# A change to a kernel

A Trainium2 kernel in raw Bass. Each change is traced through the code before it is run; then its result is given, and at the end why.

## The inputs

From the reference program:

~~~python
kernel_name = 'mk_cond_resid_d2_seqx_r2_4a87ed'
_drawn_inputs = setup_inputs
def setup_inputs(seed: int=0):
    np.random.seed(seed)
    _w = jnp.asarray
    def _rec_inputs():
        import jax
        import jax.numpy as jnp
        _rk = jax.random.key(seed)
        x = -0.000125 + 0.9999 * jax.random.normal(jax.random.fold_in(_rk, 1), (4, 1024, 512), jnp.float32)
        _lenS = 1024 - jax.random.randint(jax.random.fold_in(_rk, 7), (4,), 0, max(1, 1024 // 4) + 1, jnp.int32)
        _lenS2 = 1024 - jax.random.randint(jax.random.fold_in(_rk, 8), (4,), 0, max(1, 1024 // 4) + 1, jnp.int32)
        cond_1024 = 0.00513981 + 1.0024 * jax.random.normal(jax.random.fold_in(_rk, 11), (4, 512), jnp.float32)
        return (x, cond_1024)
    x, cond_1024 = _rec_inputs()
    def _L0_cond_setup():
        import jax, jax.numpy as jnp
        import numpy as np
        IN_FEATURES = 512
        OUT_FEATURES = 512
        BATCH = 32
        SEQ = 512
        EPS = 1e-08
        key = jax.random.key(seed)
        k1, k2, k3 = jax.random.split(key, 3)
        Efou = jax.random.normal(k1, (BATCH, SEQ, IN_FEATURES), dtype=jnp.float32)
        y = jax.random.normal(k2, (BATCH, IN_FEATURES), dtype=jnp.float32)
        weight = jax.random.normal(k3, (IN_FEATURES, OUT_FEATURES), dtype=jnp.float32)
        return {'Efou': Efou, 'y': y, 'weight': weight}
    _L0_cond_all = _L0_cond_setup()
    _L0_cond_in = {k: v for k, v in _L0_cond_all.items() if k in ('weight',)}
    del _L0_cond_all
    def _L1_cond_setup():
        import jax, jax.numpy as jnp
        import numpy as np
        D, HS, HE, E, K = (512, 1024, 512, 8, 2)
        B, T = (4, 512)
        N_SHARED = 1
        key = jax.random.key(seed)
        ks = jax.random.split(key, 9)
        g = lambda k, shape, s: jax.random.normal(k, shape, jnp.float32) * s
        return {'x': g(ks[0], (B, T, D), 1.0), 't_emb': g(ks[1], (B, D), 1.0), 'router_W': g(ks[2], (2 * D, E), 0.01), 'router_bias': jnp.zeros((E,), jnp.float32), 'w1': g(ks[3], (D, HS), 0.02), 'w3': g(ks[4], (D, HS), 0.02), 'w2': g(ks[5], (HS, D), 0.02), 'W1e': g(ks[6], (E, D, HE), 0.02), 'W2e': g(ks[7], (E, HE, D), 0.02)}
    _L1_cond_all = _L1_cond_setup()
    _L1_cond_in = {k: v for k, v in _L1_cond_all.items() if k in ('router_W', 'router_bias', 'w1', 'w3', 'w2', 'W1e', 'W2e')}
    del _L1_cond_all
    return {'x': x, 'cond_1024': cond_1024, 'L0_cond_weight': _L0_cond_in['weight'], 'L1_cond_router_W': _L1_cond_in['router_W'], 'L1_cond_router_bias': _L1_cond_in['router_bias'], 'L1_cond_w1': _L1_cond_in['w1'], 'L1_cond_w3': _L1_cond_in['w3'], 'L1_cond_w2': _L1_cond_in['w2'], 'L1_cond_W1e': _L1_cond_in['W1e'], 'L1_cond_W2e': _L1_cond_in['W2e']}
def setup_inputs(seed=0):
    import zlib
    import numpy as np
    out = dict(_drawn_inputs(seed))
    spreads = {'L1_cond_router_bias': (0.0, 0.769)}
    factors = {'L1_cond_router_W': 19.985}
    for name, (base, spread) in spreads.items():
        noise = np.random.default_rng([zlib.crc32(name.encode()), seed]).standard_normal(out[name].shape)
        drawn = base * np.exp(spread * noise) if base else spread * noise
        out[name] = jnp.asarray(drawn.astype(out[name].dtype))
    for name, factor in factors.items():
        out[name] = (out[name] * factor).astype(out[name].dtype)
    return out
~~~

## The kernel

This version passes the check below. Parts that the changes do not touch are left out, as marked.

~~~python
import numpy as np
import concourse.bass as bass
from concourse import mybir
from concourse.alu_op_type import AluOpType as ALU
from contextlib import ExitStack
FP32 = mybir.dt.float32
FP32R = mybir.dt.float32r
INT32 = mybir.dt.int32
ACT = mybir.ActivationFunctionType
AX = mybir.AxisListType
P = 128
BATCH, SEQ, D = 4, 1024, 512
TOK = BATCH * SEQ
DC = D // P
HS = 1024
HC = HS // P
HE = 512
E = 8
K = 2
BLK = 512
NBLK = TOK // BLK
SUB = BLK // P
NT = TOK // P
RING = 4
TILES = K * TOK // P + E - 1
PAIR = 2
PADDED = -(-TILES // PAIR) * PAIR
SLOTS = PADDED * P
TURNS = TILES // RING
PADROWS = P
EPS = 1e-8
THIRD = 1.0 / 3.0
PIECE = 1024
HALF = DC * D
EP = E * 2 * HALF // PIECE
WRING = 4
HRING = 2 * WRING
KIB = 1024
C_ID, C_TRI, C_ONE, C_THR, C_REV, C_TIX, C_END = 0, 128, 256, 384, 416, 424, 424 + TILES
def piece_at(n, hc):
    if isinstance(n, int) and n < 2:
        half, m = HC // 2 * n, hc
    elif hc % 2 == 0:
        half, m = HC // 4 * (n + 2), hc // 2
    else:
        return None
    return half * 2 + m, half + m // 2, half + (m + 1) // 2, m % 2
def shared_moe_kernel(nc, xT, w0, condT, router_w, router_b, shared_w, expert_w, consts, tokid, padslots, padrows, out):
    ctx = ExitStack()
    with ctx:
        base = -(-nc.sbuf_base // 128) * 128
        def sb(name, shape, dt, kib):
            return nc.alloc_sbuf_tensor_at(name, [P] + shape, dt, offset=base + int(kib * KIB))
        def sem(name):
            return ctx.enter_context(nc.semaphore(name))
        x1t = sb("x1t", [2, DC, BLK], FP32, 0)
        w13h = sb("w13h", [HC, 2, DC, P], FP32R, 16)
        w13l = sb("w13l", [HC, 2, DC, P], FP32R, 48)
# ... lines 59 to 62 left out
        xin = sb("xin", [2, DC, BLK], FP32, 144)
        we = sb("we", [WRING, 2, 2, 2, DC // 2, D], FP32R, 0)
        ehl = sb("ehl", [2, 2, PIECE], FP32R, 0)
        eraw = sb("eraw", [2, 2, PIECE], FP32, 0)
        xh = sb("xh", [2, DC, BLK], FP32R, 128)
        xl = sb("xl", [2, DC, BLK], FP32R, 112)
        xg = sb("xg", [RING, D], FP32, 144)
        xgth = sb("xgth", [2, DC, P], FP32R, 152)
        xgtl = sb("xgtl", [2, DC, P], FP32R, 156)
        hid = sb("hid", [2, HE], FP32, 128)
        hidth = sb("hidth", [2, DC, P], FP32R, 132)
        hidtl = sb("hidtl", [2, DC, P], FP32R, 136)
        ys = sb("ys", [RING, D], FP32, 176)
        xs = sb("xs", [2, PAIR, D], FP32, 192)
        x1tok = sb("x1tok", [2, SUB, D], FP32, 160)
        w0sq = sb("w0sq", [DC, D], FP32, 160)
        xres = sb("xres", [SUB, D], FP32, 160)
        outst = sb("outst", [SUB, D], FP32, 168)
        condb = sb("condb", [DC, BATCH, P], FP32, 176)
        gh = sb("gh", [2, BLK], FP32R, 176)
        gl = sb("gl", [2, BLK], FP32R, 180)
        w0s = sb("w0s", [DC, D], FP32, 184)
        sil = sb("sil", [2, BLK], FP32, 184)
        gm = sb("gm", [2, BLK], FP32, 188)
        wraw = sb("wraw", [2, 1024], FP32, 192)
        rt = sb("rt", [8, NT * E], FP32, 192)
        at = [200.0]
        def small(name, shape, dt=FP32):
            n = 1
            for s in shape:
                n *= s
            t = sb(name, shape, dt, at[0])
            at[0] += -(-n * 4 // 32) * 32 / KIB
            assert base + at[0] * KIB <= nc.sbuf_usable_end
            return t
        cst = small("cst", [C_END])
        ident, tri, ones = cst[:, C_ID:C_ID + P], cst[:, C_TRI:C_TRI + P], cst[:, C_ONE:C_ONE + P]
        rw = small("rw", [2 * DC, E])
        rb = small("rb", [E])
        cnd = small("cnd", [DC, BATCH])
        mod = small("mod", [DC, BATCH])
        modsq = small("modsq", [DC, BATCH])
        dvar = small("dvar", [DC, BATCH])
        dtmp = small("dtmp", [DC, BATCH])
        dsc = small("dsc", [DC, BATCH])
        rconst = small("rconst", [BATCH, E])
        score = small("score", [NT, E])
        tid = small("tid", [NT], INT32)
        rec = small("rec", [K, NT, 2], INT32)
        sadr = small("sadr", [K, NT], INT32)
        slot = small("slot", [PADDED, 2], INT32)
        turn_of = small("turn_of", [TILES], INT32)
        place_of = small("place_of", [TILES], INT32)
        loads = small("loads", [3, E], INT32)
        o8 = small("o8", [8, E])
        e8 = small("e8", [6, E])
        s32 = small("s32", [8, NT])
        six = [small(f"six{k}", [1], INT32) for k in range(RING)]
        bank = [ctx.enter_context(nc.psum_tensor(f"bank{i}", [P, 512], FP32)) for i in range(8)]
        lin_ps, tok_ps, misc_ps, logit_ps = bank[0:2], bank[2:4], bank[6], bank[7]
        a_ps, b_ps, o_ps = bank[0:2], bank[2:4], bank[4:8]
        rank_ps = bank[0]
        xt_ps, h_ps, ht_ps, y_ps = bank[0:2], bank[2:4], bank[4:6], bank[6:8]
        x1t_d = nc.dram_tensor("x1t_d", [NBLK, P, DC, BLK], FP32)
        x1_d = nc.dram_tensor("x1_d", [TOK + PADROWS, D], FP32)
        xs_d = nc.dram_tensor("xs_d", [SLOTS, D], FP32)
        we_d = nc.dram_tensor("we_d", [EP, P, 2, PIECE], FP32R)
        slots_d = nc.dram_tensor("slots_d", [SLOTS, 2], INT32)
        small_in = sem("small_in")
        cond_in, w0_in = sem("cond_in"), sem("w0_in")
        pads_in = sem("pads_in")
        xin_in = [sem(f"xin_in{j}") for j in range(2)]
        wraw_in = [sem(f"wraw_in{j}") for j in range(2)]
        xh_ready, xl_ready = sem("xh_ready"), sem("xl_ready")
        wmh_ready, wml_ready = sem("wmh_ready"), sem("wml_ready")
        prep = sem("prep")
        misc_done = sem("misc_done")
        root = sem("root")
        lin_done = sem("lin_done")
        x1t_done = sem("x1t_done")
        tok_done = sem("tok_done")
        x1_done = sem("x1_done")
        x1t_out = [sem(f"x1t_out{j}") for j in range(2)]
        x1_out = [sem(f"x1_out{j}") for j in range(2)]
        w_high, w_split = sem("w_high"), sem("w_split")
        logit_done, score_done = sem("logit_done"), sem("score_done")
        ab_done, sil_done = sem("ab_done"), sem("sil_done")
        gm_done = sem("gm_done")
        gh_ready, gl_ready = sem("gh_ready"), sem("gl_ready")
        down_done, o_done = sem("down_done"), sem("o_done")
        xres_in, out_stored = sem("xres_in"), sem("out_stored")
        step = sem("step")
        mask_done, rank_mm, rank_done = sem("mask_done"), sem("rank_mm"), sem("rank_done")
        sadr_done, listed, slots_in, tables_done = sem("sadr_done"), sem("listed"), sem("slots_in"), sem("tables_done")
        er_in = [sem(f"er_in{j}") for j in range(2)]
        eh_ready, el_ready = sem("eh_ready"), sem("el_ready")
        ehl_out = [sem(f"ehl_out{j}") for j in range(2)]
        we_in = [sem(f"we_in{i}") for i in range(HRING)]
        weights_in = sem("weights_in")
        rows_in = [sem(f"rows_in{j}") for j in range(2)]
        staged = [sem(f"staged{j}") for j in range(2)]
        issue = sem("issue")
        ixc = sem("ixc")
        xg_in = [sem(f"xg_in{j}") for j in range(2)]
# ... lines 167 to 170 left out
        added = sem("added")
        block = ctx.enter_context(nc.Block())
        @block.sync
        def _(sp):
            for j in range(2):
                sp.sem_inc(x1t_out[j], 16)
                sp.sem_inc(x1_out[j], 16)
                sp.sem_inc(ehl_out[j], 16)
            sp.dma_start(cnd[:, :, :], condT).then_inc(cond_in, 16)
            sp.dma_start(w0s[:, :, :], w0).then_inc(w0_in, 16)
            sp.dma_start(rw[:, :, :], router_w).then_inc(small_in, 16)
            sp.dma_start(xin[:, 0], xT[0]).then_inc(xin_in[0], 16)
            sp.dma_start(cst[:, :], consts).then_inc(small_in, 16)
            sp.dma_start(rb[:, :], router_b).then_inc(small_in, 16)
            sp.dma_start(tid[:, :], tokid).then_inc(small_in, 16)
            sp.dma_start(xin[:, 1], xT[1]).then_inc(xin_in[1], 16)
            for j in range(2):
# ... lines 188 to 191 left out
            def swap_x(n, j, source):
                sp.wait_ge(x1t_done, 4 * n + 4 + 2)
                sp.dma_start(x1t_d[bass.ds(n, 1)].rearrange("a p c t -> p (a c) t"), x1t[:, j]).then_inc(x1t_out[j], 16)
                sp.wait_ge(xh_ready, 4 * n + 4)
                sp.dma_start(xin[:, j], source).then_inc(xin_in[j], 16)
            with sp.Fori(0, NBLK // 2 - 1) as h:
                for j in range(2):
                    n = 2 * h + j
                    swap_x(n, j, xT[bass.ds(n + 2, 1)].rearrange("a p c t -> p (a c) t"))
                    sp.wait_ge(w_split, n + 1)
                    sp.dma_start(wraw[:, j, :], shared_w[bass.ds(n + 2, 1)].rearrange("a p n -> p (a n)")).then_inc(wraw_in[j], 16)
            for j in range(2):
                n = NBLK - 2 + j
# ... lines 205 to 211 left out
            for j in range(2):
                sp.wait_ge(x1t_out[j], 16 * NBLK // 2 + 16)
                sp.wait_ge(x1_out[j], 16 * NBLK // 2 + 16)
            sp.wait_ge(tok_done, 4 * NBLK + 5)
            sp.dma_start(eraw[:, 0, 1], expert_w[0]).then_inc(er_in[0], 16)
            def load_res(n):
                sp.wait_ge(o_done, 4 * n)
                sp.dma_start(xres[:, :, :], x1_d[bass.ds(n * BLK, BLK), :].rearrange("(s p) d -> p s d", p=P)).then_inc(xres_in, 16)
            def store_out(n):
                sp.wait_ge(o_done, 4 * n + 4)
                sp.dma_start(out[bass.ds(n * BLK, BLK), :].rearrange("(s p) d -> p s d", p=P), outst[:, :, :]).then_inc(out_stored, 16)
            def load_x1t(n, j):
                sp.wait_ge(xh_ready, 4 * (NBLK + n + 1))
                sp.wait_ge(xl_ready, 4 * (NBLK + n + 1))
                sp.dma_start(xin[:, j], x1t_d[bass.ds(n + 2, 1)].rearrange("a p c t -> p (a c) t")).then_inc(xin_in[j], 16)
            def move_piece(n, hc):
                q, _, half, j = piece_at(n, hc)
                if q + 1 < EP:
                    sp.wait_ge(ehl_out[1 - j], 16 * half + 16)
                    sp.dma_start(eraw[:, 1 - j, 1], expert_w[q + 1]).then_inc(er_in[1 - j], 16)
                sp.wait_ge(el_ready, q + 1)
                sp.dma_start(we_d[q].rearrange("p s n -> p (s n)").bitcast(FP32), ehl[:, j].bitcast(FP32)).then_inc(ehl_out[j], 16)
# ... lines 234 to 243 left out
            def table(row_, r, most):
                return sp.value_load(loads[0:1, row_, r:r + 1], min_val=0, max_val=most)
            def load_weight(i, e, place):
                sp.dma_start(we[:, place, i % 2].rearrange("p a h s c n -> p (a h) (s c n)").bitcast(FP32),
                             we_d[bass.ds(e * 4 + i % 2 * 2, 2)].rearrange("h p s n -> p h (s n)").bitcast(FP32)).then_inc(we_in[i % HRING], 16)
            def weight_loaded(i):
                sp.wait_ge(we_in[i % HRING], 16 * (i // HRING) + 16)
                sp.sem_inc(weights_in, 1)
            sp.wait_ge(tables_done, 3)
            first = [table(0, r, E - 1) for r in range(WRING)]
# ... lines 254 to 267 left out
            for r in range(WRING, E):
                e, place, over = table(0, r, E - 1), table(1, r, WRING - 1), table(2, r, TILES)
                sp.wait_ge(mm2_done, over + 1)
                for i in (2 * r, 2 * r + 1):
                    load_weight(i, e, bass.ds(place, 1))
                    weight_loaded(i)
            sp.wait_ge(pads_in, 48)
            sp.wait_ge(out_stored, 16 * NBLK)
            sp.wait_ge(added, 16 * TILES)
        @block.tensor
        def _(pe):
            pe.sem_inc(lin_done, 1)
            pe.sem_inc(tok_done, 5)
            pe.sem_inc(mm2_done, 1)
            pe.wait_ge(prep, 3)
            for o in range(DC):
                for c in range(DC):
                    last = pe.matmul(misc_ps[:, o * BATCH:(o + 1) * BATCH], w0sq[:, c, o * P:(o + 1) * P], modsq[:, c, :],
                                     start=(c == 0), stop=(c == DC - 1))
            last.then_inc(misc_done, 1)
            def condition_logits():
                pe.wait_ge(prep, 4)
                pe.wait_ge(small_in, 64)
                for b in range(BATCH):
                    for c in range(DC):
                        last = pe.matmul(misc_ps[:, 16 + b * E:16 + (b + 1) * E], condb[:, c, b, :], rw[:, DC + c, :],
                                         start=(c == 0), stop=(c == DC - 1))
                last.then_inc(misc_done, 1)
            def linear(n, wb, j):
                for o in range(DC):
                    pe.wait_ge(x1t_done, 4 * n + o + 1)
                    for c in range(DC):
                        if o == 0:
                            pe.wait_ge(xl_ready, 4 * n + c + 1)
                        w_hi, w_lo = wmh[:, wb, c, o * P:(o + 1) * P], wml[:, wb, c, o * P:(o + 1) * P]
                        pe.matmul(lin_ps[o % 2][:, :], w_hi, xh[:, j, c, :], start=(c == 0), stop=False)
                        pe.matmul(lin_ps[o % 2][:, :], w_hi, xl[:, j, c, :], start=False, stop=False)
                        last = pe.matmul(lin_ps[o % 2][:, :], w_lo, xh[:, j, c, :], start=False, stop=(c == DC - 1))
                    last.then_inc(lin_done, 1)
            def by_token(n, j):
                pe.wait_ge(x1t_done, 4 * n + DC + 2)
                for s in range(SUB):
                    pe.wait_ge(x1_done, 4 * n + s + 1)
                    for o in range(DC):
                        pe.matmul(logit_ps[:, bass.ds((n * SUB + s) * E, E)], x1t[:, j, o, s * P:(s + 1) * P], rw[:, o, :],
                                  start=(o == 0), stop=(o == DC - 1))
                    for o in range(DC):
                        last = pe.transpose(tok_ps[s % 2][:, o * P:(o + 1) * P], x1t[:, j, o, s * P:(s + 1) * P], ident)
                    last.then_inc(tok_done, 1)
            for n in range(NBLK):
                if n % 2 == 0:
                    pe.wait_ge(wml_ready, DC * (n // 2 + 1))
                linear(n, n // 2 % 2, n % 2)
                if n:
                    by_token(n - 1, (n - 1) % 2)
                else:
                    condition_logits()
            by_token(NBLK - 1, 1)
            def up(n, hc, j):
                q = HC * n + hc
                if hc == 0:
                    pe.wait_ge(xl_ready, 4 * (NBLK + n + 1))
                pe.wait_ge(gm_done, q + 1)
                for ps, m in ((a_ps, 0), (b_ps, 1)):
                    for c in range(DC):
                        w_hi, w_lo = w13h[:, hc, m, c, :], w13l[:, hc, m, c, :]
                        pe.matmul(ps[hc % 2][:, :], w_hi, xh[:, j, c, :], start=(c == 0), stop=False)
                        pe.matmul(ps[hc % 2][:, :], w_hi, xl[:, j, c, :], start=False, stop=False)
                        last = pe.matmul(ps[hc % 2][:, :], w_lo, xh[:, j, c, :], start=False, stop=(c == DC - 1))
                last.then_inc(ab_done, 1)
            def down(n, hc):
                q = HC * n + hc
                pe.wait_ge(gl_ready, q + 1)
                if hc == 0:
                    pe.wait_ge(o_done, 4 * n)
                k = hc % 2
                for s in range(SUB):
                    g_hi, g_lo = gh[:, k, s * P:(s + 1) * P], gl[:, k, s * P:(s + 1) * P]
                    pe.matmul(o_ps[s][:, :], g_hi, w2h[:, hc, :], start=(hc == 0), stop=False)
                    pe.matmul(o_ps[s][:, :], g_hi, w2l[:, hc, :], start=False, stop=False)
                    last = pe.matmul(o_ps[s][:, :], g_lo, w2h[:, hc, :], start=False, stop=(hc == HC - 1))
                last.then_inc(down_done, 1)
            def shared_block(n, j):
                for hc in range(HC):
                    up(n, hc, j)
                    if hc:
                        down(n, hc - 1)
                    else:
                        down(n - 1, HC - 1)
            pe.wait_ge(w_split, HC)
            pe.wait_ge(x1t_done, DC * NBLK + 2)
            pe.wait_ge(x1_done, SUB * NBLK + 2)
            up(0, 0, 0)
            pe.wait_ge(logit_done, 1)
# ... lines 362 to 365 left out
            for hc in range(HC):
                if hc == 5:
                    pe.wait_ge(mask_done, 1)
                    pe.wait_ge(gm_done, HC + 4 + 1 + 2)
                    pe.matmul(rank_ps[:, 0:NT * E], tri, rt[:, 4, :], start=True, stop=True)
                    pe.matmul(rank_ps[:, NT * E:2 * NT * E], ones, rt[:, 4, :], start=True, stop=True).then_inc(rank_mm, 1)
                if hc == 6:
                    pe.wait_ge(rank_done, 1)
# ... lines 374 to 381 left out
            def transpose_x(t, k, turn):
                if k % PAIR == 0:
                    pe.wait_ge(xg_in[k // PAIR % 2], 16 * turn + 16)
                pe.wait_ge(xgt_done, t + 1)
                for c in range(DC):
                    last = pe.transpose(xt_ps[k % 2][:, c * P:(c + 1) * P], xg[:, k % RING, c * P:(c + 1) * P], ident)
                last.then_inc(tx_done, 1)
            def transpose_h(t, k):
                pe.wait_ge(hid_done, t + 1 + 2)
                pe.wait_ge(hidt_done, t + 1)
                for c in range(DC):
                    last = pe.transpose(ht_ps[k % 2][:, c * P:(c + 1) * P], hid[:, k % 2, c * P:(c + 1) * P], ident)
                last.then_inc(th_done, 1)
            def product(ps, high, low, place, m):
                for c in range(DC):
                    w_hi, w_lo = (we[:, bass.ds(place, 1), m, c // 2, part, c % 2, :].rearrange("p a n -> p (a n)") for part in range(2))
                    pe.matmul(ps, high[:, c, :], w_hi, start=(c == 0), stop=False)
                    pe.matmul(ps, high[:, c, :], w_lo, start=False, stop=False)
                    last = pe.matmul(ps, low[:, c, :], w_hi, start=False, stop=(c == DC - 1))
                return last
            def expert_of(t):
                return (pe.value_load(turn_of[0:1, bass.ds(t, 1)], min_val=0, max_val=E - 1),
                        pe.value_load(place_of[0:1, bass.ds(t, 1)], min_val=0, max_val=WRING - 1))
            def matmul1(t, k):
                turn, place = expert_of(t)
                pe.wait_ge(weights_in, 2 * turn + 1)
                pe.wait_ge(xgt_done, t + 1 + 2)
                pe.wait_ge(hid_done, t + 1)
                product(h_ps[k % 2][:, :], xgth[:, k % 2], xgtl[:, k % 2], place, 0).then_inc(mm1_done, 1)
            def matmul2(t, k):
                turn, place = expert_of(t)
                pe.wait_ge(weights_in, 2 * turn + 2)
                pe.wait_ge(hidt_done, t + 1 + 2)
                pe.wait_ge(ys_done, t + 1)
                product(y_ps[k % 2][:, :], hidth[:, k % 2], hidtl[:, k % 2], place, 1).then_inc(mm2_done, 1)
# ... lines 417 to 422 left out
            transpose_x(1, 1, 0)
            pe.wait_ge(o_done, SUB * NBLK)
            transpose_h(0, 0)
            with pe.Fori(0, TURNS) as i:
# ... lines 427 to 437 left out
                transpose_h(t, t)
            matmul2(TILES - 1, TILES - 1)
        @block.scalar
        def _(act):
            act.sem_inc(x1_done, 2)
            act.sem_inc(hid_done, 2)
            def x_high(j, c):
                act.activation(xh[:, j, c, :], xin[:, j, c, :], ACT.Copy).then_inc(xh_ready, 1)
            def weight_high(b):
                if b > 1:
                    act.wait_ge(lin_done, 2 * DC * (b - 1) + 1)
                for c in range(DC):
                    act.activation(wmh[:, b % 2, c, :], w0s[:, c, :], ACT.Copy,
                                   scale=mod[:, c, b:b + 1]).then_inc(wmh_ready, 1)
            def by_token(n, turn, j):
                act.wait_ge(x1_out[j], 16 * turn + 16)
                for s in range(SUB):
                    act.wait_ge(tok_done, 4 * n + s + 1 + 5)
                    act.activation(x1tok[:, j, s, :], tok_ps[s % 2][:, :], ACT.Copy).then_inc(x1_done, 1)
                act.wait_ge(x1_done, SUB * n + SUB + 2)
                act.dma_start(x1_d[bass.ds(n * BLK, BLK), :].rearrange("(s p) d -> p s d", p=P), x1tok[:, j]).then_inc(x1_out[j], 16)
            act.wait_ge(w0_in, 16)
            act.wait_ge(prep, 1)
            weight_high(0)
            act.wait_ge(xin_in[0], 16)
            for c in range(DC):
                x_high(0, c)
            act.wait_ge(prep, 5)
            act.activation(dtmp[:, :, :], dvar[:, :, :], ACT.Sqrt).then_inc(root, 1)
            for n in range(NBLK):
                act.wait_ge(xin_in[(n + 1) % 2], 16 * ((n + 1) // 2) + 16)
                act.wait_ge(lin_done, DC * n + 1)
                for c in range(DC):
                    x_high((n + 1) % 2, c)
                if n % 2 == 0 and n + 2 < NBLK:
                    weight_high(n // 2 + 1)
                act.wait_ge(wraw_in[n % 2], 16 * (n // 2) + 16)
                act.activation(w13h[:, n].rearrange("p m c n -> p (m c n)"), wraw[:, n % 2, :], ACT.Copy).then_inc(w_high, 1)
                if n:
                    by_token(n - 1, (n - 1) // 2, (n - 1) % 2)
            by_token(NBLK - 1, (NBLK - 1) // 2, 1)
            def w2_high(g):
                act.wait_ge(wraw_in[g % 2], 16 * ((HC + g) // 2) + 16)
                act.wait_ge(lin_done, DC * NBLK + 1)
                act.activation(w2h[:, 2 * g:2 * g + 2, :].rearrange("p b n -> p (b n)"), wraw[:, g % 2, :],
                               ACT.Copy).then_inc(w_high, 1)
            w2_high(0)
            act.wait_ge(logit_done, 1)
            act.activation(score[:, :, :], score[:, :, :], ACT.Sigmoid).then_inc(score_done, 1)
            def gate(n, hc):
                act.wait_ge(ab_done, HC * n + hc + 1)
                act.activation(sil[:, hc % 2, :], a_ps[hc % 2][:, :], ACT.Silu).then_inc(sil_done, 1)
            def hidden_high(n, hc):
                act.wait_ge(gm_done, HC * n + hc + 1 + 2)
                act.activation(gh[:, hc % 2, :], gm[:, hc % 2, :], ACT.Copy).then_inc(gh_ready, 1)
            def next_high(n, hc, j, turn):
                if hc == 2:
                    act.wait_ge(xin_in[(j + 1) % 2], 16 * turn + 16)
                    act.wait_ge(ab_done, HC * n)
                if 2 <= hc < 2 + DC:
                    x_high((j + 1) % 2, hc - 2)
            def piece_high(n, hc):
                if piece_at(n, hc):
                    _, half, _, j = piece_at(n, hc)
                    act.wait_ge(er_in[j], 16 * half + 16)
                    act.activation(ehl[:, j, 0], eraw[:, j, 1], ACT.Copy).then_inc(eh_ready, 1)
            def block_steps(n, j, turn, pieces=True):
                for hc in range(HC):
                    gate(n, hc)
                    if turn is not None:
                        next_high(n, hc, j, turn)
                    hidden_high(n, hc)
                    if pieces:
                        piece_high(n, hc)
# ... lines 512 to 523 left out
            def load_rows(t, k, turn):
                j = k // PAIR % 2
                act.wait_ge(staged[j], 16 * turn + 16)
                act.dma_start(xg[:, k % RING:k % RING + PAIR, :],
                              xs_d[bass.ds(t * P, PAIR * P), :].rearrange("(t p) d -> p t d", p=P)).then_inc(xg_in[j], 16)
            act.wait_ge(xl_ready, DC * 2 * NBLK)
            load_rows(0, 0, 0)
            load_rows(PAIR, PAIR, 0)
            block_steps(NBLK - 1, 1, None, False)
            def take_x(t, k):
                act.wait_ge(tx_done, t + 1)
                act.activation(xgth[:, k % 2].rearrange("p c n -> p (c n)"), xt_ps[k % 2][:, :], ACT.Copy).then_inc(xgth_done, 1)
            def experts_step(t, k, turn, more=True, rows=True):
                act.wait_ge(mm1_done, t + 1)
                act.activation(hid[:, k % 2, :], h_ps[k % 2][:, :], ACT.Gelu).then_inc(hid_done, 1)
                if more:
                    take_x(t + 1, k + 1)
                    if k % PAIR == 0 and rows:
                        load_rows(t + RING, k, turn + 1)
                act.wait_ge(th_done, t + 1)
                act.activation(hidth[:, k % 2].rearrange("p c n -> p (c n)"), ht_ps[k % 2][:, :], ACT.Copy).then_inc(hidth_done, 1)
            take_x(0, 0)
            with act.Fori(0, TURNS) as i:
                for k in range(RING):
                    experts_step(RING * i + k, k, i)
            for t in range(RING * TURNS, TILES):
                experts_step(t, t, 0, t + 1 < TILES, False)
        @block.vector
        def _(dve):
            steps = [0]
            def then(ins):
                steps[0] += 1
                ins.then_inc(step, 1)
                dve.wait_ge(step, steps[0])
            dve.sem_inc(x1t_done, 2)
            dve.sem_inc(gm_done, 2)
            dve.sem_inc(xgt_done, 2)
            dve.sem_inc(hidt_done, 2)
            dve.sem_inc(ys_done, 2)
            dve.wait_ge(cond_in, 16)
            dve.tensor_scalar(mod[:, :, :], cnd[:, :, :], float(np.float32(1.0) / np.sqrt(np.float32(D))), None, ALU.mult).then_inc(prep, 1)
            dve.wait_ge(prep, 1)
            dve.tensor_tensor(modsq[:, :, :], mod[:, :, :], mod[:, :, :], ALU.mult).then_inc(prep, 1)
            dve.wait_ge(w0_in, 16)
            dve.tensor_tensor(w0sq[:, :, :], w0s[:, :, :], w0s[:, :, :], ALU.mult).then_inc(prep, 1)
            def x_low(m, j, c):
                dve.wait_ge(xh_ready, DC * m + c + 1)
                dve.tensor_tensor(xl[:, j, c, :], xin[:, j, c, :], xh[:, j, c, :].bitcast(FP32), ALU.subtract).then_inc(xl_ready, 1)
            def weight_low(b, c):
                dve.wait_ge(wmh_ready, DC * b + c + 1)
                dve.scalar_tensor_tensor(wml[:, b % 2, c, :], w0s[:, c, :], mod[:, c, b:b + 1],
                                         wmh[:, b % 2, c, :].bitcast(FP32), ALU.mult, ALU.subtract).then_inc(wml_ready, 1)
            for c in range(DC):
                weight_low(0, c)
            for c in range(DC):
                x_low(0, 0, c)
            dve.tensor_copy(condb[:, :, :, :], cnd[:, :, :].unsqueeze(3).to_broadcast([P, DC, BATCH, P])).then_inc(prep, 1)
            dve.wait_ge(misc_done, 1)
            dve.tensor_scalar(dvar[:, :, :].rearrange("p c b -> p (c b)"), misc_ps[:, 0:DC * BATCH], EPS, None,
                              ALU.add).then_inc(prep, 1)
            dve.wait_ge(root, 1)
            then(dve.reciprocal(dsc[:, :, :], dtmp[:, :, :]))
            then(dve.tensor_tensor(dtmp[:, :, :], dsc[:, :, :], dsc[:, :, :], ALU.mult))
            then(dve.tensor_tensor(dtmp[:, :, :], dtmp[:, :, :], dvar[:, :, :], ALU.mult))
            then(dve.tensor_scalar(dtmp[:, :, :], dtmp[:, :, :], -0.5, 1.5, ALU.mult, ALU.add))
            then(dve.tensor_tensor(dsc[:, :, :], dsc[:, :, :], dtmp[:, :, :], ALU.mult))
            for n in range(NBLK):
                j = n % 2
                for o in range(DC):
                    dve.wait_ge(lin_done, DC * n + o + 1 + 1)
                    if o == 0:
                        dve.wait_ge(x1t_out[j], 16 * (n // 2) + 16)
                        if n:
                            dve.wait_ge(tok_done, 4 * n - 4 + 5)
                    dve.scalar_tensor_tensor(x1t[:, j, o, :], lin_ps[o % 2][:, :], dsc[:, o, n // 2:n // 2 + 1],
                                             xin[:, j, o, :], ALU.mult, ALU.add).then_inc(x1t_done, 1)
                    x_low(n + 1, (n + 1) % 2, o)
                    if j == 0 and n + 2 < NBLK:
                        weight_low(n // 2 + 1, o)
                dve.wait_ge(w_high, n + 1)
                w_hi = w13h[:, n].rearrange("p m c n -> p (m c n)").bitcast(FP32)
                dve.tensor_tensor(w13l[:, n].rearrange("p m c n -> p (m c n)"), wraw[:, j, :], w_hi, ALU.subtract).then_inc(w_split, 1)
            def w2_low(g):
                dve.wait_ge(w_high, HC + g + 1)
                dve.tensor_tensor(w2l[:, 2 * g:2 * g + 2, :].rearrange("p b n -> p (b n)"), wraw[:, g % 2, :],
                                  w2h[:, 2 * g:2 * g + 2, :].rearrange("p b n -> p (b n)").bitcast(FP32),
                                  ALU.subtract).then_inc(w_split, 1)
            w2_low(0)
            dve.wait_ge(misc_done, 2)
            then(dve.tensor_copy(rconst[:, :, :].rearrange("p b e -> p (b e)"), misc_ps[:, 16:16 + BATCH * E]))
            dve.wait_ge(tok_done, 4 * NBLK + 5)
            dve.tensor_tensor(score[:, :, :].rearrange("p (b t) e -> p b t e", b=BATCH),
                              logit_ps[:, 0:NT * E].rearrange("p (b t e) -> p b t e", b=BATCH, e=E),
                              rconst[:, :, :].unsqueeze(2).to_broadcast([P, BATCH, NT // BATCH, E]), ALU.add).then_inc(logit_done, 1)
            def product(n, hc):
                dve.wait_ge(sil_done, HC * n + hc + 1)
                dve.tensor_tensor(gm[:, hc % 2, :], sil[:, hc % 2, :], b_ps[hc % 2][:, :], ALU.mult).then_inc(gm_done, 1)
            def hidden_low(n, hc):
                dve.wait_ge(gh_ready, HC * n + hc + 1)
                dve.tensor_tensor(gl[:, hc % 2, :], gm[:, hc % 2, :], gh[:, hc % 2, :].bitcast(FP32), ALU.subtract).then_inc(gl_ready, 1)
            def output(n):
                dve.wait_ge(down_done, HC * (n + 1))
                dve.wait_ge(xres_in, 16 * (n + 1))
                dve.wait_ge(out_stored, 16 * n)
                for s in range(SUB):
                    dve.scalar_tensor_tensor(outst[:, s, :], o_ps[s][:, :], THIRD, xres[:, s, :], ALU.mult, ALU.add).then_inc(o_done, 1)
            def block_step(n, hc, j, more):
                product(n, hc)
                if more and 2 <= hc < 2 + DC:
                    x_low(NBLK + n + 1, (j + 1) % 2, hc - 2)
                hidden_low(n, hc)
            def row(r, shape=(NT, E), dt=None):
                v = rt[:, r, :] if dt is None else rt[:, r, :].bitcast(dt)
                return v.rearrange("p (a b) -> p a b", b=shape[1])
            def per_tile(v):
                return v.unsqueeze(2).to_broadcast([P, NT, E])
            def per_expert(v):
                return v.unsqueeze(1).to_broadcast([P, NT, E])
            SEL, KEY, CHOICE, MASK = 0, 1, (2, 3), 4
            rev = cst[:, C_REV:C_REV + E]
            def choose(k):
                then(dve.tensor_reduce(s32[:, 0, :], row(SEL), AX.X, ALU.max))
                then(dve.tensor_tensor(row(KEY), row(SEL), per_tile(s32[:, 0, :]), ALU.is_equal))
                then(dve.tensor_tensor(row(KEY), row(KEY), per_expert(rev), ALU.mult))
                then(dve.tensor_reduce(s32[:, 0, :], row(KEY), AX.X, ALU.max))
                then(dve.tensor_tensor(row(CHOICE[k]), row(KEY), per_tile(s32[:, 0, :]), ALU.is_equal))
                then(dve.tensor_tensor(row(KEY), score[:, :, :], row(CHOICE[k]), ALU.mult))
                then(dve.tensor_reduce(s32[:, 1 + k, :], row(KEY), AX.X, ALU.add))
                if k == 0:
                    then(dve.scalar_tensor_tensor(row(SEL), row(CHOICE[0]), -3.0e38, row(SEL), ALU.mult, ALU.add))
            def gates():
                then(dve.tensor_tensor(s32[:, 3, :], s32[:, 1, :], s32[:, 2, :], ALU.add))
                then(dve.tensor_scalar(s32[:, 4, :], s32[:, 3, :], 1e-9, None, ALU.add))
                then(dve.reciprocal(s32[:, 5, :], s32[:, 4, :]))
                then(dve.tensor_scalar(s32[:, 6, :], s32[:, 3, :], 1e-9, None, ALU.is_gt))
                then(dve.tensor_scalar(s32[:, 7, :], s32[:, 6, :], -1.0 / K, 1.0 / K, ALU.mult, ALU.add))
                then(dve.tensor_tensor(s32[:, 5, :], s32[:, 5, :], s32[:, 6, :], ALU.mult))
                for k in range(K):
                    then(dve.tensor_tensor(s32[:, 1 + k, :], s32[:, 1 + k, :], s32[:, 5, :], ALU.mult))
                    then(dve.tensor_tensor(s32[:, 1 + k, :], s32[:, 1 + k, :], s32[:, 7, :], ALU.add))
                    then(dve.tensor_scalar(rec[:, k, :, 1].bitcast(FP32), s32[:, 1 + k, :], THIRD, None, ALU.mult))
                    then(dve.tensor_copy(rec[:, k, :, 0], tid[:, :]))
            WITHIN, TOTAL, PING, PONG, POS = 0, 1, 5, 6, 7
            def scan_tiles():
                src = TOTAL
                for d, dst in ((1, PING), (2, PONG), (4, PING), (8, PONG), (16, PING)):
                    dve.tensor_copy(row(dst)[:, 0:d, :], row(src)[:, 0:d, :])
                    then(dve.tensor_tensor(row(dst)[:, d:NT, :], row(src)[:, d:NT, :], row(src)[:, 0:NT - d, :], ALU.add))
                    src = dst
# ... lines 673 to 687 left out
            def slot_rows():
                for k in range(K):
                    pos = s32[:, 3, :].bitcast(INT32)
                    tile_, part = s32[:, 4, :].bitcast(INT32), s32[:, 5, :].bitcast(INT32)
                    then(dve.tensor_tensor(row(PONG), row(CHOICE[k]), row(POS), ALU.mult))
                    then(dve.tensor_reduce(s32[:, 0, :], row(PONG), AX.X, ALU.add))
                    then(dve.tensor_copy(pos, s32[:, 0, :]))
                    then(dve.tensor_single_scalar(tile_, pos, 7, ALU.logical_shift_right))
                    then(dve.tensor_single_scalar(part, pos, P - 1, ALU.bitwise_and))
                    dve.scalar_tensor_tensor(sadr[:, k, :], part, float(PADDED), tile_, ALU.mult, ALU.add).then_inc(sadr_done, 1)
            def turns():
                some, upto, place, last, turn = (o8[:, r, :] for r in (0, 1, 2, 3, 4))
# ... lines 700 to 717 left out
                def pick(row_, wanted, values):
                    then(dve.tensor_tensor(match, turn.unsqueeze(1).to_broadcast([P, E, E]),
                                           wanted.unsqueeze(2).to_broadcast([P, E, E]), ALU.is_equal))
                    then(dve.tensor_tensor(match, match, values.unsqueeze(1).to_broadcast([P, E, E]), ALU.mult))
                    then(dve.tensor_reduce(o8[:, 5, :], match, AX.X, ALU.add))
                    return dve.tensor_copy(loads[:, row_, :], o8[:, 5, :])
                then(pick(0, last, index))
                then(dve.tensor_scalar(last, last, float(-WRING), None, ALU.add))
                pick(2, last, e8[:, 1, :]).then_inc(tables_done, 1)
            def tile_tables():
                then(dve.tensor_scalar(o8[:, 7, :], o8[:, 0, :], -2.0 * TILES, 2.0 * TILES, ALU.mult, ALU.add))
# ... lines 729 to 739 left out
            def piece_low(n, hc):
                if piece_at(n, hc):
                    q, _, _, j = piece_at(n, hc)
                    dve.wait_ge(eh_ready, q + 1)
                    dve.tensor_tensor(ehl[:, j, 1], eraw[:, j, 1], ehl[:, j, 0].bitcast(FP32), ALU.subtract).then_inc(el_ready, 1)
# ... lines 745 to 788 left out
            def take_x(t, k):
                dve.wait_ge(xgth_done, t + 1)
                dve.tensor_tensor(xgtl[:, k % 2].rearrange("p c n -> p (c n)"), xt_ps[k % 2][:, :],
                                  xgth[:, k % 2].rearrange("p c n -> p (c n)").bitcast(FP32), ALU.subtract).then_inc(xgt_done, 1)
            def take_h(t, k):
                dve.wait_ge(hidth_done, t + 1)
                dve.tensor_tensor(hidtl[:, k % 2].rearrange("p c n -> p (c n)"), ht_ps[k % 2][:, :],
                                  hidth[:, k % 2].rearrange("p c n -> p (c n)").bitcast(FP32), ALU.subtract).then_inc(hidt_done, 1)
            def take_y(t, k, reused=True):
                dve.wait_ge(mm2_done, t + 1 + 1)
                if reused:
                    dve.wait_ge(added, 16 * (t + 1 - RING))
                dve.tensor_scalar(ys[:, k % RING, :], y_ps[k % 2][:, :], slot[:, bass.ds(t, 1), 1].bitcast(FP32), None,
                                  ALU.mult).then_inc(ys_done, 1)
            take_x(0, 0)
            output(NBLK - 1)
# ... lines 805 to 824 left out
        def _(pool):
            IO = bass.IndirectOffsetOnAxis
            pool.wait_ge(pads_in, 48)
            for k in range(K):
                pool.wait_ge(sadr_done, k + 1)
                for i in range(NT):
                    pool.indirect_dma_start(slots_d[:, :], IO(sadr[:, k, i:i + 1], 0), rec[:, k, i, :], None).then_inc(listed, 16)
            pool.wait_ge(listed, 16 * K * NT)
            pool.dma_start(slot[:, :, :], slots_d[:, :].rearrange("(p t) c -> p t c", p=P)).then_inc(slots_in, 16)
            pool.wait_ge(slots_in, 16)
# ... lines 835 to 837 left out
            def store_rows(g):
                pool.wait_ge(rows_in[g % 2], 16 * PAIR * (g // 2 + 1))
                pool.dma_start(xs_d[g * PAIR * P:(g + 1) * PAIR * P, :].rearrange("(t p) d -> p t d", p=P),
                               xs[:, g % 2]).then_inc(staged[g % 2], 16)
# ... lines 842 to 850 left out
            def scatter(t, k, copies):
                if not isinstance(t, int) or t:
                    pool.wait_ge(added, 16 * t)
                pool.tensor_copy(six[k][:, :], slot[:, bass.ds(t, 1), 0]).then_inc(ixc, 1)
                pool.wait_ge(ys_done, t + 1 + 2)
                pool.wait_ge(ixc, copies)
                pool.sem_inc(issue, 1)
                pool.indirect_dma_start(out[:, :], IO(six[k][:, :], 0), ys[:, k, :], None,
                                        compute_op=ALU.add).then_inc(added, 16)
# ... lines 860 to 865 left out
            for t in range(RING * TURNS, TILES):
                scatter(t, t % RING, t + 1)
def _by_partition(a, chunks):
    a = a.reshape(*a.shape[:-2], chunks, P, a.shape[-1])
    return np.ascontiguousarray(np.swapaxes(a, -3, -2))
def _constants():
    c = np.zeros((P, C_END), np.float32)
    c[:, C_ID:C_ID + P] = np.eye(P)
    c[:, C_TRI:C_TRI + P] = np.triu(np.ones((P, P)), 1)
    c[:, C_ONE:C_ONE + P] = 1.0
    c[:, C_THR:C_THR + NT] = P * np.arange(NT)
    c[:, C_REV:C_REV + E] = E - np.arange(E)
    c[:, C_TIX:C_TIX + TILES] = np.arange(TILES)
    tokid = (P * np.arange(NT)[None, :] + np.arange(P)[:, None]).astype(np.int32)
    pads = np.zeros((P, PADDED, 2), np.int32)
    pads[:, :, 0] = TOK + np.arange(P)[:, None]
    return c, tokid, pads.reshape(P, 2 * PADDED)
def kernel(**inputs):
# ... lines 884 to 906 left out
    args = {n: nc.dram_tensor(n, v.shape, mybir.dt.from_np(v.dtype), kind="ExternalInput").ap() for n, v in arrays.items()}
    out = nc.dram_tensor("out", (TOK + PADROWS, D), FP32, kind="ExternalOutput").ap()
# ... lines 909 to 912 left out
~~~

## The check

Each version is built for the chip and then run in the instruction-level simulator with its race detector on. The run must end, and the outputs must be finite and agree with the reference within bounds. A version can fail by a data race, a semaphore race, a deadlock, NaN or inf, wrong values, a read of memory that it has not written, or a refusal by the build. The simulator fills memory that was never written with NaN and refuses most reads of bytes that still belong to an earlier tile. The race detector takes semaphore waits and drains, with what follows from them, as order. Queue order serves between TensorE's matmuls and transposes, except in the row-tile case below; on another engine it does not order a compute instruction's write after an earlier compute instruction's read, whatever the distance. It also counts as data races, when nothing orders them, two engines on one PSUM bank and 32-partition quadrant, reads included; two matmuls from different row tiles of one tiling mode into one bank and quadrant; and two Pool instructions in which different Q7 cores both read or both write the same 16 partitions, the cores being counted from each operand's start partition. A wait on an engine's compute instruction covers its earlier compute instructions. Most reads of SBUF or PSUM bytes last written under another tensor's name are refused, padding included.

## Change 1, to the kernel above

~~~diff
--- before.py
+++ after.py
@@ -78,7 +78,9 @@
         w0sq = sb("w0sq", [DC, D], FP32, 160)
         xres = sb("xres", [SUB, D], FP32, 160)
         outst = sb("outst", [SUB, D], FP32, 168)
-        condb = sb("condb", [DC, BATCH, P], FP32, 176)
+        idrw = sb("idrw", [DC, P + E], FP32, 176)
+        condp = sb("condp", [DC, BATCH, E], FP32, 179)
+        logp = sb("logp", [NT, DC, E], FP32, 180)
         gh = sb("gh", [2, BLK], FP32R, 176)
         gl = sb("gl", [2, BLK], FP32R, 180)
         w0s = sb("w0s", [DC, D], FP32, 184)
@@ -118,11 +120,14 @@
         e8 = small("e8", [6, E])
         s32 = small("s32", [8, NT])
         six = [small(f"six{k}", [1], INT32) for k in range(RING)]
-        bank = [ctx.enter_context(nc.psum_tensor(f"bank{i}", [P, 512], FP32)) for i in range(8)]
-        lin_ps, tok_ps, misc_ps, logit_ps = bank[0:2], bank[2:4], bank[6], bank[7]
+        pairs = [ctx.enter_context(nc.psum_tensor(f"banks{2 * i}", [P, 2, 512], FP32)) for i in range(4)]
+        bank = [pairs[i // 2][:, i % 2, :] for i in range(8)]
+        lin_ps, tok_ps, misc_ps = bank[0:2], pairs[1:3], bank[6]
         a_ps, b_ps, o_ps = bank[0:2], bank[2:4], bank[4:8]
         rank_ps = bank[0]
         xt_ps, h_ps, ht_ps, y_ps = bank[0:2], bank[2:4], bank[4:6], bank[6:8]
+        def chunks(s):
+            return tok_ps[s % 2][:, :, 0:2 * (P + E)].rearrange("p b (c n) -> p b c n", c=2)
         x1t_d = nc.dram_tensor("x1t_d", [NBLK, P, DC, BLK], FP32)
         x1_d = nc.dram_tensor("x1_d", [TOK + PADROWS, D], FP32)
         xs_d = nc.dram_tensor("xs_d", [SLOTS, D], FP32)
@@ -145,6 +150,7 @@
         x1t_out = [sem(f"x1t_out{j}") for j in range(2)]
         x1_out = [sem(f"x1_out{j}") for j in range(2)]
         w_high, w_split = sem("w_high"), sem("w_split")
+        part_done = sem("part_done")
         logit_done, score_done = sem("logit_done"), sem("score_done")
         ab_done, sil_done = sem("ab_done"), sem("sil_done")
         gm_done = sem("gm_done")
@@ -288,10 +294,9 @@
             def condition_logits():
                 pe.wait_ge(prep, 4)
                 pe.wait_ge(small_in, 64)
-                for b in range(BATCH):
-                    for c in range(DC):
-                        last = pe.matmul(misc_ps[:, 16 + b * E:16 + (b + 1) * E], condb[:, c, b, :], rw[:, DC + c, :],
-                                         start=(c == 0), stop=(c == DC - 1))
+                for c in range(DC):
+                    last = pe.matmul(misc_ps[:, 16:16 + BATCH * E], ones, condp[:, c].rearrange("p b e -> p (b e)"),
+                                     start=(c == 0), stop=(c == DC - 1))
                 last.then_inc(misc_done, 1)
             def linear(n, wb, j):
                 for o in range(DC):
@@ -305,14 +310,15 @@
                         last = pe.matmul(lin_ps[o % 2][:, :], w_lo, xh[:, j, c, :], start=False, stop=(c == DC - 1))
                     last.then_inc(lin_done, 1)
             def by_token(n, j):
+                if n == 0:
+                    pe.wait_ge(prep, 6)
                 pe.wait_ge(x1t_done, 4 * n + DC + 2)
                 for s in range(SUB):
                     pe.wait_ge(x1_done, 4 * n + s + 1)
+                    pe.wait_ge(part_done, 4 * n + s + 1)
                     for o in range(DC):
-                        pe.matmul(logit_ps[:, bass.ds((n * SUB + s) * E, E)], x1t[:, j, o, s * P:(s + 1) * P], rw[:, o, :],
-                                  start=(o == 0), stop=(o == DC - 1))
-                    for o in range(DC):
-                        last = pe.transpose(tok_ps[s % 2][:, o * P:(o + 1) * P], x1t[:, j, o, s * P:(s + 1) * P], ident)
+                        last = pe.matmul(tok_ps[s % 2][:, o // 2, o % 2 * (P + E):(o % 2 + 1) * (P + E)],
+                                         x1t[:, j, o, s * P:(s + 1) * P], idrw[:, o, :], start=True, stop=True)
                     last.then_inc(tok_done, 1)
             for n in range(NBLK):
                 if n % 2 == 0:
@@ -453,7 +459,8 @@
                 act.wait_ge(x1_out[j], 16 * turn + 16)
                 for s in range(SUB):
                     act.wait_ge(tok_done, 4 * n + s + 1 + 5)
-                    act.activation(x1tok[:, j, s, :], tok_ps[s % 2][:, :], ACT.Copy).then_inc(x1_done, 1)
+                    act.activation(x1tok[:, j, s, :].rearrange("p (b c n) -> p b c n", b=2, c=2), chunks(s)[:, :, :, 0:P],
+                                   ACT.Copy).then_inc(x1_done, 1)
                 act.wait_ge(x1_done, SUB * n + SUB + 2)
                 act.dma_start(x1_d[bass.ds(n * BLK, BLK), :].rearrange("(s p) d -> p s d", p=P), x1tok[:, j]).then_inc(x1_out[j], 16)
             act.wait_ge(w0_in, 16)
@@ -556,6 +563,7 @@
                 ins.then_inc(step, 1)
                 dve.wait_ge(step, steps[0])
             dve.sem_inc(x1t_done, 2)
+            dve.sem_inc(part_done, 2)
             dve.sem_inc(gm_done, 2)
             dve.sem_inc(xgt_done, 2)
             dve.sem_inc(hidt_done, 2)
@@ -577,7 +585,9 @@
                 weight_low(0, c)
             for c in range(DC):
                 x_low(0, 0, c)
-            dve.tensor_copy(condb[:, :, :, :], cnd[:, :, :].unsqueeze(3).to_broadcast([P, DC, BATCH, P])).then_inc(prep, 1)
+            dve.wait_ge(small_in, 64)
+            dve.tensor_tensor(condp[:, :, :, :], cnd[:, :, :].unsqueeze(3).to_broadcast([P, DC, BATCH, E]),
+                              rw[:, DC:2 * DC, :].unsqueeze(2).to_broadcast([P, DC, BATCH, E]), ALU.mult).then_inc(prep, 1)
             dve.wait_ge(misc_done, 1)
             dve.tensor_scalar(dvar[:, :, :].rearrange("p c b -> p (c b)"), misc_ps[:, 0:DC * BATCH], EPS, None,
                               ALU.add).then_inc(prep, 1)
@@ -587,6 +597,13 @@
             then(dve.tensor_tensor(dtmp[:, :, :], dtmp[:, :, :], dvar[:, :, :], ALU.mult))
             then(dve.tensor_scalar(dtmp[:, :, :], dtmp[:, :, :], -0.5, 1.5, ALU.mult, ALU.add))
             then(dve.tensor_tensor(dsc[:, :, :], dsc[:, :, :], dtmp[:, :, :], ALU.mult))
+            dve.tensor_copy(idrw[:, :, 0:P], ident.unsqueeze(1).to_broadcast([P, DC, P]))
+            dve.tensor_copy(idrw[:, :, P:P + E], rw[:, 0:DC, :]).then_inc(prep, 1)
+            def logit_parts(n):
+                for s in range(SUB):
+                    dve.wait_ge(tok_done, 4 * n + s + 1 + 5)
+                    dve.tensor_copy(logp[:, SUB * n + s].rearrange("p (b c) e -> p b c e", b=2),
+                                    chunks(s)[:, :, :, P:P + E]).then_inc(part_done, 1)
             for n in range(NBLK):
                 j = n % 2
                 for o in range(DC):
@@ -603,6 +620,9 @@
                 dve.wait_ge(w_high, n + 1)
                 w_hi = w13h[:, n].rearrange("p m c n -> p (m c n)").bitcast(FP32)
                 dve.tensor_tensor(w13l[:, n].rearrange("p m c n -> p (m c n)"), wraw[:, j, :], w_hi, ALU.subtract).then_inc(w_split, 1)
+                if n:
+                    logit_parts(n - 1)
+            logit_parts(NBLK - 1)
             def w2_low(g):
                 dve.wait_ge(w_high, HC + g + 1)
                 dve.tensor_tensor(w2l[:, 2 * g:2 * g + 2, :].rearrange("p b n -> p (b n)"), wraw[:, g % 2, :],
@@ -610,10 +630,12 @@
                                   ALU.subtract).then_inc(w_split, 1)
             w2_low(0)
             dve.wait_ge(misc_done, 2)
+            dve.wait_ge(part_done, SUB * NBLK + 2)
             then(dve.tensor_copy(rconst[:, :, :].rearrange("p b e -> p (b e)"), misc_ps[:, 16:16 + BATCH * E]))
-            dve.wait_ge(tok_done, 4 * NBLK + 5)
+            then(dve.tensor_tensor(logp[:, :, 0:2, :], logp[:, :, 0:2, :], logp[:, :, 2:4, :], ALU.add))
+            then(dve.tensor_tensor(score[:, :, :], logp[:, :, 0, :], logp[:, :, 1, :], ALU.add))
             dve.tensor_tensor(score[:, :, :].rearrange("p (b t) e -> p b t e", b=BATCH),
-                              logit_ps[:, 0:NT * E].rearrange("p (b t e) -> p b t e", b=BATCH, e=E),
+                              score[:, :, :].rearrange("p (b t) e -> p b t e", b=BATCH),
                               rconst[:, :, :].unsqueeze(2).to_broadcast([P, BATCH, NT // BATCH, E]), ALU.add).then_inc(logit_done, 1)
             def product(n, hc):
                 dve.wait_ge(sil_done, HC * n + hc + 1)
~~~

### Trace

1. The diff, hunk by hunk.
 - SBUF: `condb` goes. New are `idrw` at 176 KiB (4·136·4 = 2176 bytes), `condp` at 179 KiB (512 bytes) and `logp` at 180 KiB (32·4·8·4 = 4096 bytes).
 - PSUM: eight one-bank tensors become four two-bank `pairs`, and `bank[i]` becomes a view. `tok_ps` is now `pairs[1:3]`: buffer 0 is banks 2 and 3, buffer 1 is banks 4 and 5. `logit_ps` goes and `chunks(s)` is new.
 - New semaphore `part_done`, preloaded with 2 by the vector queue.
 - `condition_logits`: four matmuls of `ones` against `condp`.
 - PE `by_token`: waits on `prep` 6 and `part_done`; four matmuls against `idrw` replace the logit matmuls and the transposes.
 - ACT `by_token`: reads `chunks(s)[:, :, :, 0:P]`.
 - DVE setup: `condp` product after `small_in` 64; two `idrw` copies, the second raising `prep`.
 - DVE loop: `logit_parts(n - 1)`, and `logit_parts(NBLK - 1)` after the loop.
 - DVE score: sums over `logp`; the `tok_done` wait goes and a `part_done` wait comes.

2. SBUF overlaps. `idrw` ends at 178.125 KiB, `condp` occupies 179 to 179.5, `logp` 180 to 184, and `w0s` starts at 184, so the new tensors are disjoint. Later owners are `gh` (176 to 180), `gl` (180 to 184) and `ys`. The first `gh` write waits for `gm_done` 3, which DVE raises after `logit_parts(7)` has waited for `tok_done` 4·7+3+6 = 37, the last read of `idrw`, and after `misc_done` 2, the last read of `condp`. The last reads of `logp` go through `then`, which waits on `step` before `gl` is written. These overlaps are ordered.

3. First writers. `idrw[:, :, 0:P]` comes from `ident`, `idrw[:, :, P:P + E]` from `rw`. Both inputs are covered by `dve.wait_ge(small_in, 64)`, the four loads of 16. `prep` counts: mod 1, modsq 2, w0sq 3, condp 4, dvar 5, idrw 6. PE waits for 4 before `condp` and 6 before `idrw`, and a wait covers earlier DVE instructions, so the first copy is covered too.

4. Arithmetic. With `x1t` stationary, `out[token, n]` sums `x1t[f, token]·idrw[f, o, n]`. The first 128 columns are the transpose, the last 8 are chunk o's logits. Chunk o lands in bank o // 2 at column 136·(o % 2), so one bank holds 272 of 512 columns. In `chunks`, (b, c) gives o = 2b + c, and `x1tok` is split as (b c n) = 256b + 128c + n, which matches. `logp` uses the same order. The adds give chunks 0+2 and 1+3, then their sum, then `rconst`. `ones` times `condp` gives the sum over features of cond·rw on every partition, at column 8b + e as `rconst` expects.

5. Does the second `start=True` in a bank spoil the first chunk? The Trainium skill's PSUM page says `first_mm` clears bits over the bank, not data, and each matmul here is a whole group. The first chunk remains readable.

6. Operands. Matmul outputs are 136 columns inside one bank. The ACT and DVE reads are fp32 with three free dimensions over two banks of the same partitions. The `condp` product has three free dimensions, as has the older `score` add with its broadcast operand. GpSimd gets no PSUM operand. Nothing here asks for a refusal.

7. Deadlock? PE `by_token(0)` at s = 2 needs `part_done` 3, so DVE must finish `logit_parts(0)` at s = 0. DVE reaches it after its n = 1 trip, which needs `lin_done` up to 4·1+3+2 = 9. `linear(1)` is issued before `by_token(0)`, so that is met. DVE's n = 2 trip needs `tok_done` 4·2−4+5 = 9, the end of `by_token(0)`, and its own `logit_parts(0)` precedes that. At the end, `by_token(7)` at s = 3 needs `part_done` 4·7+3+1 = 32, that is 30 copies, through n = 7, s = 1, and these follow `tok_done` 35. No cycle appears.

8. Reuse of `tok_ps` inside the token loop. PE at (n, s) waits for `x1_done` and `part_done` ≥ 4n+s+1. With 2 preloaded, both readers have finished through sub-block 4n+s−2, the last user of that buffer. PE's rewrite is ordered after both readers.

9. Are the two readers ordered against each other? ACT has `act.wait_ge(tok_done, 4 * n + s + 1 + 5)` and then reads columns 0 to 127 of each 136 in `tok_ps[s % 2]`. DVE has `dve.wait_ge(tok_done, 4 * n + s + 1 + 5)` and then reads columns 128 to 135 of the same banks. For n = 0, s = 0 both wait for 6 and both touch banks 2 and 3 on all four quadrants.

10. Does another wait order that pair? On DVE, `logit_parts(0)` follows `dve.wait_ge(w_high, 2)`. ACT raises `w_high` to 2 before it enters `by_token(0)`, so this orders earlier ACT work, not the `x1tok` copy. DVE never waits on `x1_done` in this stretch, and ACT's `by_token` waits on neither `part_done` nor `w_split`. PE's waits on both come only two sub-blocks later. The pair is unordered in both directions.

11. Do reads of disjoint columns count? The check names two engines on one bank and quadrant, reads included. The Trainium skill's PSUM page measured ScalarE-read against VectorE-read raising `PSUM_COLLISION` even at disjoint columns. A middle trip repeats it: n = 4, s = 1, both wait for `tok_done` 4·4+1+6 = 23 and both read banks 4 and 5. The last, n = 7, s = 3, has both at 37. The conflict is therefore present for all 32 sub-blocks.

12. The hand-over to the shared block. After `by_token(7, 1)`, PE waits for `w_split` 8, `x1t_done` 34 and `x1_done` 34, and `up(0, 0, 0)` waits for `xl_ready` 36 and `gm_done` 1, which the preload meets. It then writes `a_ps[0]` (bank 0) and `b_ps[0]` (bank 2). DVE's `logit_parts(7)` at s = 2 reads banks 2 and 3, and PE's last `part_done` wait of 32 covers only through s = 1. `w_split` 8 is raised before `logit_parts(6)`. `pe.wait_ge(logit_done, 1)` comes only after `up(0, 0, 0)`. That is a second unordered pair, a matmul write against a DVE read of bytes it may overwrite.

13. Weighing. Layout, first writes, arithmetic, operands and semaphore counts hold. The ACT and DVE reads of `tok_ps` have no order on any schedule and occur first, at n = 0, s = 0. The write of bank 2 in `up(0, 0, 0)` comes later. The forecast is a data race, reported as a PSUM bank conflict between ScalarE and VectorE.

Verdict before the run: it fails with a data race (chance of passing: 4 in 100).

### Result

The version failed with a data race.

~~~text
PsumBankConflict: PSUM bank conflict (core 0): Activation READ(banks2) and the earlier DVE READ(banks2) both use PSUM bank 2, partitions 0-31, and nothing orders them: the earlier instruction is DVE instruction #43 and engine Activation is only synchronized with DVE instructions through #36.
Prior Instruction I-4832 : DVE TensorCopy wait:S[tok_done]>=6 out=[dt.float32@logp_74_set:[[1024, 128], [1, 32]]] in=[dt.float32@banks2_set+128:[[1024, 128], [512, 2], [136, 2], [1, 8]]]  update:S[part_done]++1
Current Instruction I-4124 : ACT Activation wait:S[tok_done]>=6 out=[dt.float32@x1tok_68_set:[[4096, 128], [1, 512]]] in=[dt.float32@banks2_set:[[1024, 128], [512, 2], [136, 2], [1, 128]], 0, 1, 0] func=ActivationFunctionType.Copy  update:S[x1_done]++1
~~~

## Trying a fix

Steps 9 to 11 found this: bank 2 is read by `DVE TensorCopy` into `logp` and `ACT Activation` into `x1tok`, both waiting only for `tok_done` 6. DVE should wait for ACT's `x1_done`. Step 12's write in `up(0, 0, 0)` likewise needs PE to wait for `part_done` 34.

~~~diff
--- before.py
+++ after.py
@@ -364,4 +364,5 @@
             pe.wait_ge(x1t_done, DC * NBLK + 2)
             pe.wait_ge(x1_done, SUB * NBLK + 2)
+            pe.wait_ge(part_done, SUB * NBLK + 2)
             up(0, 0, 0)
             pe.wait_ge(logit_done, 1)
@@ -602,5 +603,5 @@
             def logit_parts(n):
                 for s in range(SUB):
-                    dve.wait_ge(tok_done, 4 * n + s + 1 + 5)
+                    dve.wait_ge(x1_done, 4 * n + s + 1 + 2)
                     dve.tensor_copy(logp[:, SUB * n + s].rearrange("p (b c) e -> p b c e", b=2),
                                     chunks(s)[:, :, :, P:P + E]).then_inc(part_done, 1)
~~~

With 2 preloaded, `x1_done` 4n+s+3 means that ACT's copy of that sub-block is over, and that copy followed `tok_done`, so the matmuls are ordered too. PE rewrites the pair only after `part_done`. The new risk is a cycle, but ACT's `by_token` never waits for the same sub-block's `part_done`, and `logit_parts(7)` needs nothing from `up`. Rounding in the regrouped logits, which could alter a close expert choice, remains a small risk. Chance of passing: 87 in 100.

The patched version passed the check.

The pass confirms that the patched waits leave no reported conflict; this version was not run on a chip. No run tested PE's new wait alone, and `part_done` 33 would cover bank 2. DVE's copy can no longer start before ACT's ends.

## Why change 1 failed

The rule that decides the case is in the check's text, and the Trainium skill's PSUM page states it too: two engines on one bank and quadrant collide, reads and disjoint columns included. On a chip, overlapping reads would do harm: the page measured errors and wrong data for a ScalarE read against a VectorE read.

In the passing kernel the logits had bank 7 to themselves until DVE read them, and only ACT read `tok_ps`, so PE's wait for `x1_done` 34 covered its readers before `up(0, 0, 0)`.

The trace in hindsight. Steps 9 to 11 decided it.

Step 12's second fault was not reached by the failing run, and no run reported it. The patched version has a wait for it, so its absence there does not test the step.

The patched version keeps the layout, `condp`, `idrw` and the sums of steps 3 to 6, and its pass supports them in the simulator. It also keeps the `part_done` counts of step 7 and ran to the end with them, with DVE's copies now behind `x1_done`.

To carry over. When a change packs a second result into a PSUM bank and quadrant that another engine already reads, check that the two readers are ordered against each other, not only after the matmul. Disjoint columns and reads on both sides do not help.
